# A change to a kernel

A Trainium2 kernel in raw Bass. Each change is traced through the code before it is run; then its result is given, and at the end why.

## The inputs

From the reference program:

~~~python
kernel_name = 'mk_seq_preln_d1_jaxref_r8_f4f777'
_drawn_inputs = setup_inputs
def setup_inputs(seed: int=0):
    np.random.seed(seed)
    _w = jnp.asarray
    def _L0_attn_setup():
        import jax, jax.numpy as jnp
        import numpy as np
        import math
        D = 128
        H = 16
        HEAD_D = D // H
        T = 256
        B = 4
        key = jax.random.key(seed)
        k1, k2, k3 = jax.random.split(key, 3)
        x = jax.random.normal(k1, (B, T, D), dtype=jnp.float32)
        w_attn = jax.random.normal(k2, (D, D + 2 * HEAD_D), dtype=jnp.float32) * (1.0 / math.sqrt(D))
        w_proj = jax.random.normal(k3, (D, D), dtype=jnp.float32) * (1.0 / math.sqrt(D))
        return {'x': x, 'w_attn': w_attn, 'w_proj': w_proj}
    _L0_attn_in = _L0_attn_setup()
    def _L0_ffn_setup():
        import jax, jax.numpy as jnp
        import numpy as np
        DIM = 128
        HEADS = 8
        NUM_EXPERTS = 8192
        NUM_KEYS = 32
        DIM_KEY = 64
        TOPK = 16
        def _rmsnorm(v, g):
            scale = jnp.sqrt(jnp.asarray(v.shape[-1], v.dtype))
            n = jnp.maximum(jnp.linalg.norm(v, axis=-1, keepdims=True), 1e-12)
            return v / n * g * scale
        key = jax.random.key(seed)
        ks = jax.random.split(key, 6)
        B, N = (2, 64)
        x = jax.random.normal(ks[0], (B, N, DIM), dtype=jnp.float32)
        gamma = jnp.ones((DIM,), dtype=jnp.float32)
        wq = jax.random.normal(ks[1], (2 * HEADS * DIM_KEY, DIM), dtype=jnp.float32) * 0.02
        keys = jax.random.normal(ks[2], (HEADS, NUM_KEYS, 2, DIM_KEY), dtype=jnp.float32) * 0.02
        table_down = jax.random.normal(ks[3], (NUM_EXPERTS, DIM), dtype=jnp.float32) * 0.02
        table_up = jax.random.normal(ks[4], (NUM_EXPERTS, DIM), dtype=jnp.float32) * 0.02
        return {'x': x, 'gamma': gamma, 'wq': wq, 'keys': keys, 'table_down': table_down, 'table_up': table_up}
    _L0_ffn_in = _L0_ffn_setup()
    _d = {'L0_attn_x': _L0_attn_in['x'], 'L0_attn_w_attn': _L0_attn_in['w_attn'], 'L0_attn_w_proj': _L0_attn_in['w_proj'], 'L0_ffn_gamma': _L0_ffn_in['gamma'], 'L0_ffn_wq': _L0_ffn_in['wq'], 'L0_ffn_keys': _L0_ffn_in['keys'], 'L0_ffn_table_down': _L0_ffn_in['table_down'], 'L0_ffn_table_up': _L0_ffn_in['table_up']}
    _x0 = _d['L0_attn_x']
    _d['L0_attn_x'] = jax.random.normal(jax.random.fold_in(jax.random.key(seed), 1), (16, 256, 128), dtype=_x0.dtype)
    del _x0
    return _d
def setup_inputs(seed=0):
    import zlib
    import numpy as np
    out = dict(_drawn_inputs(seed))
    spreads = {'L0_ffn_gamma': (1.0, 0.6)}
    factors = {'L0_ffn_wq': 8.0, 'L0_ffn_keys': 8.0, 'L0_ffn_table_down': 8.0, 'L0_ffn_table_up': 8.0}
    for name, (base, spread) in spreads.items():
        noise = np.random.default_rng([zlib.crc32(name.encode()), seed]).standard_normal(out[name].shape)
        drawn = base * np.exp(spread * noise) if base else spread * noise
        out[name] = jnp.asarray(drawn.astype(out[name].dtype))
    for name, factor in factors.items():
        out[name] = (out[name] * factor).astype(out[name].dtype)
    return out
~~~

## The kernel

This version passes the check below. Parts that the changes do not touch are left out, as marked.

~~~python
import concourse.bass as bass
from concourse import mybir
from contextlib import ExitStack
FP32 = mybir.dt.float32
BF16 = mybir.dt.bfloat16
FP16 = mybir.dt.float16
ALU = mybir.AluOpType
ACT = mybir.ActivationFunctionType
AX = mybir.AxisListType
P = 128
BATCHES, T, D = 16, 256, 128
TILES = T // P
# ... lines 13 to 32 left out
MAX_STEPS = 12
# ... lines 34 to 38 left out
def build(nc, x, w_attn, w_proj, gamma, wq, keys, down, up, consts, out):
    ctx = ExitStack()
    with ctx:
# ... lines 42 to 119 left out
        cut = sb("cut", [P, TILES, FH])
# ... lines 121 to 154 left out
        xhat_t_made = signal("xhat_t_made")
# ... lines 156 to 165 left out
        max_scores = signal("max_scores", MAX_STEPS)
        max_kept = signal("max_kept", MAX_STEPS)
        max_step = signal("max_step", 6)
        max_tp = signal("max_tp")
        max_t_made = signal("max_t_made")
        max_row_in = signal("max_row_in", 16)
        att_scores = signal("att_scores", MAX_STEPS)
        att_probs = signal("att_probs", MAX_STEPS)
# ... lines 174 to 234 left out
        def _(eng):
# ... lines 236 to 285 left out
            def place_max_row(b):
                value = held(eng, every(max_t_made, b))
                used = held(eng, at(att_scores, b, 0))
                eng.wait_ge(max_t_made, value)
# ... lines 290 to 460 left out
        def _(eng):
            def xhat_back(b):
# ... lines 463 to 465 left out
                eng.activation(xhat_t[:, :], misc[0][:, 0:T], ACT.Copy).then_inc(xhat_t_made, 1)
# ... lines 467 to 491 left out
            def max_scores_back(b, u):
                eng.wait_ge(max_scores, at(max_scores, b, u + 1))
                if u == 0 and later(b):
                    eng.wait_ge(max_step, at(max_step, b, 0))
                if u < 4:
                    dst = halves[0][:, 4 * u:4 * u + 4, 0, :]
                    src = att[u % 2][:, :].rearrange("p (h k) -> p h k", h=4)
                else:
                    dst = late_scores[:, 2 * (u - 4):2 * (u - 3), :].rearrange("p h k -> p (h k)")
                    src = att[u % 2][:, :]
                eng.activation(dst, src, ACT.Copy).then_inc(max_kept, 1)
            def max_back(b):
# ... lines 504 to 506 left out
                eng.activation(max_t[:, :], misc[0][0:H * TILES, 0:P], ACT.Copy).then_inc(max_t_made, 1)
# ... lines 508 to 516 left out
            def invert_sums(b):
                eng.wait_ge(av_made, every(av_made, b))
                if later(b):
                    eng.wait_ge(proj_made, at(proj_made, b, 0))
                eng.activation(y_t[:, :], misc[0][:, T:2 * T], ACT.Ln).then_inc(y_log, 1)
                eng.wait_ge(y_log, every(y_log, b))
                eng.activation(y_t[:, :], y_t[:, :], ACT.Exp, scale=-1.0).then_inc(y_inverse, 1)
# ... lines 524 to 538 left out
                    eng.wait_ge(piece_tp, at(piece_tp, b, 0))
                v = sim[:, j, :].rearrange("p (h k) -> p h k", h=FH)
                eng.activation(pieces[:, j, :, 0, :], v, ACT.Copy).then_inc(sim_high, 1)
            def pieces_back(b, j):
                eng.wait_ge(piece_tp, at(piece_tp, b, j + 1))
                if later(b):
                    eng.wait_ge(scores_made, at(scores_made, b, 0))
                eng.activation(pieces_t[:, j, :, :].rearrange("p h t -> p (h t)"),
                               misc[0][:, :].bitcast(FP16), ACT.Copy).then_inc(piece_t_made, 1)
            def activate(b, j):
                if j == 0:
                    eng.preload_act_table_set("gelu_and_others")
                eng.wait_ge(hidden, at(hidden, b, 2))
                eng.activation(act_t[:, :, j * P:(j + 1) * P], score[j][:, :].rearrange("p (c t) -> p c t", t=P),
                               ACT.Gelu).then_inc(act_made, 1)
                if j == 1:
                    eng.preload_act_table_set("natural_log_exp_and_others")
            def best_exp(b, j):
                eng.wait_ge(shifted_made, at(shifted_made, b, j + 1))
                if not later(b):
                    eng.wait_ge(unit_step, 6)
                eng.activation(exps[:, j, :, :].rearrange("p h k -> p (h k)"),
                               shifted[:, j, :, :].rearrange("p h k -> p (h k)"), ACT.Exp,
                               scale=unit[:, :]).then_inc(exps_made, 1)
            def log_sum(b, j):
                eng.wait_ge(total_made, at(total_made, b, j + 1))
                eng.activation(log_total[:, j, :], total[:, j, :], ACT.Ln).then_inc(log_made, 1)
            def pair_probs(b, j, h):
                g = j * FH + h
                if h == 0:
                    eng.wait_ge(lse_step, at(lse_step, b, j + 1))
                eng.wait_ge(scores_made, at(scores_made, b, g + 1))
                if later(b):
                    eng.wait_ge(acc_added, at(acc_added, b - 1, j * (FH - 1) + max(h, 1)))
                elif g == 0:
                    eng.wait_ge(setup_dve, 3)
                    eng.wait_ge(norms_made, 1)
                eng.activation(prob[:, g, :], score[g % BUFS][:, :], ACT.Exp, bias=neg_lse[:, j, h:h + 1],
                               scale=unit[:, :]).then_inc(prob_made, 1)
            def prologue():
                eng.preload_act_table_set("natural_log_exp_and_others")
                xhat_back(0)
                qk_high_piece(0)
                v_back(0)
                copy_v(0)
                qk_middle_piece(0)
                xhat_back(1)
                for u in range(MAX_STEPS):
                    max_scores_back(0, u)
                qk_high_piece(1)
                v_back(1)
                qk_middle_piece(1)
                max_back(0)
                for u in range(MAX_STEPS):
                    att_exp(0, u)
                xhat_back(2)
                invert_sums(0)
                for u in range(MAX_STEPS):
                    max_scores_back(1, u)
                xn_back(0)
                sim_back(0, 0)
                sim_back(0, 1)
                sim_high_piece(0, 0)
                sim_high_piece(0, 1)
                copy_v(1)
                qk_high_piece(2)
                v_back(2)
                qk_middle_piece(2)
                max_back(1)
            def iteration(i, d, f, a, m, p):
# ... lines 609 to 639 stand in the diff
                if f and not a:
                    activate(i, 0)
                    activate(i, 1)
                if f:
                    best_exp(i, 1)
                    pair_probs(i, 0, 0)
                    pair_probs(i, 0, 1)
                    log_sum(i, 1)
                if a:
                    sim_back(i + 1, 0)
                    sim_back(i + 1, 1)
                if f:
                    pair_probs(i, 0, 2)
                if a:
                    sim_high_piece(i + 1, 0)
                if f:
                    pair_probs(i, 0, 3)
                if a:
                    sim_high_piece(i + 1, 1)
                if p:
                    xhat_back(i + 3)
                if f:
                    pair_probs(i, 0, 4)
                if p:
                    qk_high_piece(i + 3)
                    v_back(i + 3)
                if f:
                    pair_probs(i, 0, 5)
                    pair_probs(i, 0, 6)
                if p:
                    qk_middle_piece(i + 3)
                if f:
                    pair_probs(i, 0, 7)
                if m:
                    max_back(i + 2)
                if f:
                    for h in range(FH):
                        pair_probs(i, 1, h)
            schedule(eng, prologue, iteration)
        @block.vector
        def _(eng):
            def ln1(b):
                eng.wait_ge(x_in, every(x_in, b))
                for j in range(TILES):
                    eng.bn_stats(stat1[:, j, :], xin[:, j, :]).then_inc(ln1_step, 1)
                value = held(eng, at(ln1_step, b, TILES))
                if later(b):
                    eng.wait_ge(setup_dve, 1)
                eng.wait_ge(ln1_step, value)
                for j in range(TILES):
                    eng.bn_aggr(mv1[:, j, :], stat1[:, j, :]).then_inc(ln1_step, 1)
                eng.wait_ge(ln1_step, at(ln1_step, b, 2 * TILES))
                if later(b):
                    eng.wait_ge(rstd1_made, at(rstd1_made, b, 0))
                eng.tensor_scalar(ln_tmp[:, :], mv1[:, :, 1], LN_EPS, None, ALU.add).then_inc(ln1_step, 1)
            def qk_remainder(b):
                eng.wait_ge(qk_high, every(qk_high, b))
                eng.wait_ge(qk_made, every(qk_made, b))
                if later(b):
                    eng.wait_ge(qk_low, at(qk_low, b, 0))
                eng.tensor_tensor(qk_rest[:, :], misc[1][:, :], qk_piece[:, 0, :],
                                  ALU.subtract).then_inc(qk_rest_made, 1)
            def fold_max(b, first, last):
                if first == 0:
                    eng.wait_ge(max_kept, every(max_kept, b))
                    eng.tensor_tensor(halves[0][:, :, 1, :], late_scores[:, :, 0:P], late_scores[:, :, P:T],
                                      ALU.max).then_inc(max_step, 1)
                for n in range(max(first, 1), min(last, 5)):
                    eng.wait_ge(max_step, at(max_step, b, n))
                    wide = halves[n - 1][:, :, :, :].rearrange("p h j k -> p (h j) k")
                    half = wide.shape[2] // 2
                    eng.tensor_tensor(halves[n][:, :, :, :].rearrange("p h j k -> p (h j) k"), wide[:, :, 0:half],
                                      wide[:, :, half:2 * half], ALU.max).then_inc(max_step, 1)
                if last < 6:
                    return
                eng.wait_ge(max_step, at(max_step, b, 5))
                if later(b):
                    eng.wait_ge(max_tp, at(max_tp, b, 0))
                eng.tensor_reduce(neg_max[:, :, :], halves[4][:, :, :, :], AX.X, ALU.max,
                                  negate=True).then_inc(max_step, 1)
# ... lines 720 to 789 left out
            def select_pairs(b, j):
                n = j * PAIR_STEPS
                value = held(eng, at(pair_step, b, n + len(NEAR_BLOCKS) + 1))
                eng.wait_ge(setup_dve, 1)
                eng.wait_ge(pair_step, value)
                n += SUM_STEPS
                for h in range(FH):
                    eng.max(best[:, j, h, 0:8], near[:, h, :]).then_inc(pair_step, 1)
                for half in range(2):
                    value = held(eng, at(pair_step, b, n + (half + 1) * FH // 2))
                    eng.wait_ge(setup_dve, 1)
                    eng.wait_ge(pair_step, value)
                    for h in range(half * FH // 2, (half + 1) * FH // 2):
                        eng.match_replace(cand[:, h, 0:NEAR], best[:, j, h, 0:8], near[:, h, :],
                                          LOWEST).then_inc(pair_step, 1)
                n += FH
                for half in range(2):
                    value = held(eng, at(pair_step, b, n + (half + 1) * FH // 2))
                    eng.wait_ge(setup_dve, 1)
                    eng.wait_ge(pair_step, value)
                    for h in range(half * FH // 2, (half + 1) * FH // 2):
                        eng.max(best[:, j, h, 8:16], cand[:, h, :]).then_inc(pair_step, 1)
                n += 2 * FH
                eng.wait_ge(pair_step, at(pair_step, b, n))
                first = best[:, j, :, 0:1]
                if j == 0:
                    first = misc[1][:, FH * 2 * RANKED:FH * (2 * RANKED + 1)].unsqueeze(2)
                    eng.tensor_copy(first, best[:, j, :, 0:1]).then_inc(first_placed, 1)
                    eng.wait_ge(first_placed, every(first_placed, b))
                eng.tensor_tensor(shifted[:, j, :, :], best[:, j, :, :], first.broadcast_to([P, FH, TOPK]),
                                  ALU.subtract).then_inc(shifted_made, 1)
# ... lines 821 to 829 left out
            def sum_best(b, j):
                eng.wait_ge(exps_made, at(exps_made, b, j + 1))
                eng.tensor_reduce(total[:, j, :], exps[:, j, :, :], AX.X, ALU.add).then_inc(total_made, 1)
            def log_sum_exp(b, j):
                if later(b):
                    eng.wait_ge(prob_made, at(prob_made, b, 0))
                eng.wait_ge(log_made, at(log_made, b, j + 1))
                eng.scalar_tensor_tensor(neg_lse[:, j, :], best[:, j, :, 0], neg_unit[:, :],
                                         log_total[:, j, :], ALU.mult, ALU.subtract).then_inc(lse_step, 1)
# ... lines 839 to 846 left out
                g = FH + h
                eng.wait_ge(prob_masked, at(prob_masked, BATCHES - 1, g + 1))
                if h == 1:
                    eng.wait_ge(acc_tp, at(acc_tp, BATCHES - 1, 0))
                else:
                    eng.wait_ge(late_added, h - 1)
                so_far = prob[:, FH, :] if h == 1 else acc[:, 1, :]
                eng.tensor_tensor(acc[:, 1, :], so_far, prob[:, g, :], ALU.add).then_inc(late_added, 1)
            def gate(b, j):
                eng.wait_ge(act_made, every(act_made, b))
                if later(b):
                    eng.wait_ge(down_made, at(down_made, b, 0))
                eng.wait_ge(acc_tp, at(acc_tp, b, j + 1))
                toks = slice(j * P, (j + 1) * P)
                eng.tensor_tensor(gated_t[:, :, toks], score[j][:, :].rearrange("p (c t) -> p c t", t=P),
                                  act_t[:, :, toks], ALU.mult).then_inc(gated, 1)
            def finish(b):
                eng.wait_ge(down_made, every(down_made, b))
                if isinstance(b, int) and b == BATCHES - 1:
                    residual = x2_kept
                    eng.wait_ge(x2_copied, every(x2_copied, b))
                else:
                    residual = x2_aged
                    eng.wait_ge(x2_moved, every(x2_moved, b))
                if later(b):
                    eng.wait_ge(out_stored, at(out_stored, b, 0))
                eng.tensor_tensor(fin[:, :, :].rearrange("p j d -> p (j d)"),
                                  residual[:, :, :].rearrange("p j d -> p (j d)"),
                                  misc[1][:, 0:TILES * D], ALU.add).then_inc(fin_made, 1)
            def prologue():
                for stack in (k_ahead, k_stack):
                    eng.memset(stack[:, :], 0.0).then_inc(stack_cleared, 1)
                for stack in (q_ahead, q_stack):
                    eng.memset(stack[:, :, :].rearrange("p h t -> p (h t)"), 0.0).then_inc(stack_cleared, 1)
                ln1(0)
                eng.wait_ge(consts_in, 16)
                eng.tensor_copy(cb[:, :], consts_f[:, 0:SEL]).then_inc(setup_dve, 1)
                eng.tensor_copy(ident_h[:, :], consts_f[:, 0:P]).then_inc(setup_dve, 1)
                eng.tensor_copy(sel[:, :], consts_f[:, SEL:SEL + EXPERTS]).then_inc(setup_dve, 1)
                qk_remainder(0)
                ln1(1)
                qk_remainder(1)
                fold_max(0, 0, 6)
                ln1(2)
                eng.wait_ge(wkey_made, 1)
                eng.tensor_scalar(wkey[:, :], score[0][:, BANK:2 * BANK], gam[:, 0:1], None,
                                  ALU.mult).then_inc(wkey_read, 1)
                eng.wait_ge(wkey_read, 1)
                eng.tensor_tensor(wkey_sq[:, :], wkey[:, :], wkey[:, :], ALU.mult).then_inc(unit_step, 1)
                eng.wait_ge(weights_in, 6 * 16)
                eng.tensor_scalar(wdt[:, :], wdt[:, :], gam[:, 0:1], None, ALU.mult).then_inc(setup_done, 1)
                eng.wait_ge(norms_made, 1)
                eng.tensor_reduce(unit[:, :], score[0][:, 0:BANK], AX.X, ALU.max).then_inc(unit_step, 1)
                eng.wait_ge(unit_step, 2)
                eng.tensor_scalar(unit[:, :], unit[:, :], 1e-30, D / SIM_PEAK ** 2, ALU.max,
                                  ALU.mult).then_inc(unit_step, 1)
                eng.wait_ge(unit_step, 4)
                eng.tensor_scalar(wkey[:, :], wkey[:, :], unit_inv[:, :], None, ALU.mult).then_inc(setup_done, 1)
                eng.reciprocal(unit[:, :], unit_inv[:, :]).then_inc(unit_step, 1)
                eng.wait_ge(unit_step, 5)
                eng.tensor_scalar(neg_unit[:, :], unit[:, :], -1.0, None, ALU.mult).then_inc(unit_step, 1)
                make_y(0)
                make_x2(0)
                fold_max(1, 0, 6)
                qk_remainder(2)
            def iteration(i, d, f, a, m, p):
                if f:
                    select_keys(i, 0)
                    select_keys(i, 1)
# ... lines 916 to 942 stand in the diff
                    log_sum_exp(i, 1)
                    mask(i, 0, 1)
                    mask(i, 0, 2)
                    mask(i, 0, 3)
                    mask(i, 0, 4)
                    mask(i, 0, 5)
                if p:
                    qk_remainder(i + 3)
                if f:
                    mask(i, 0, 6)
                    mask(i, 0, 7)
                    mask(i, 1, 0)
                    if not a:
                        mask(i, 1, 1)
                        add_late_head(1)
                    for h in range(1 if a else 2, FH):
                        mask(i, 1, h)
                        if not a:
                            add_late_head(h)
                        if d and h == 4:
                            finish(i - 1)
                elif d:
                    finish(i - 1)
            schedule(eng, prologue, iteration)
        @block.tensor
        def _(eng):
            def fold_keys():
                eng.wait_ge(weights_in, 6 * 16)
                for l in range(LISTS):
                    ins = eng.matmul(score[0][:, BANK + l * KEYS:BANK + (l + 1) * KEYS], wqs[:, l * D:(l + 1) * D],
                                     keyt[:, l * KEYS:(l + 1) * KEYS], start=True, stop=True)
                ins.then_inc(wkey_made, 1)
            def two_transposes(bank, src, sig):
                for j in range(TILES):
                    ins = eng.transpose(bank[:, j * P:(j + 1) * P], src[:, j, :], ident[:, :])
                ins.then_inc(sig, 1)
            def xhat_transpose(b, reader, of_batch):
                eng.wait_ge(xhat_made, every(xhat_made, b))
                eng.wait_ge(reader, every(reader, of_batch))
                two_transposes(misc[0], xhat, xhat_tp)
            def project_qkv(b, reader, of_batch):
                eng.wait_ge(xhat_t_made, every(xhat_t_made, b))
                eng.wait_ge(reader, every(reader, of_batch))
                eng.matmul(misc[1][:, 0:T], wa[:, 0:D], xhat_t[:, :], start=True, stop=True)
                eng.matmul(misc[1][:, T:2 * T], wa[:, 2 * HD:D + 2 * HD], xhat_t[:, :],
                           start=True, stop=True).then_inc(qk_made, 1)
                for j in range(TILES):
                    ins = eng.matmul(misc[0][:, j * HD:(j + 1) * HD], xhat_t[:, j * P:(j + 1) * P],
                                     wa[:, D + HD:D + 2 * HD], start=True, stop=True)
                ins.then_inc(v_made, 1)
            def scores_for_max(b, u):
                if u == 0:
                    if later(b):
                        eng.wait_ge(att_probs, at(att_probs, b, 0))
                    eng.wait_ge(ahead_in, every(ahead_in, b))
                elif u > 1:
                    eng.wait_ge(max_kept, at(max_kept, b, u - 1))
                bank = att[u % 2]
                nh, nk, h0, j = (4, P, 4 * u, 0) if u < 4 else (2, T, 2 * (u - 4), 1)
                for n in range(nh):
                    eng.matmul(bank[:, n * nk:(n + 1) * nk], q_ahead[:, h0 + n, j * P:(j + 1) * P],
                               k_ahead[:, 0:nk], start=n == 0, stop=False)
                late = bank[:, :].rearrange("p (n k) -> p n k", k=nk)[:, :, nk - P:nk]
                ins = eng.matmul(late, ident_bf, mask_q[:, 0:nh, :], start=False, stop=True)
                ins.then_inc(max_scores, 1)
            def max_transpose(b, reader, of_batch):
                eng.wait_ge(max_step, every(max_step, b))
                eng.wait_ge(reader, every(reader, of_batch))
                eng.transpose(misc[0][0:H * TILES, 0:P], neg_max[:, :, :].rearrange("p h j -> p (h j)"),
                              ident[:, :]).then_inc(max_tp, 1)
            def scores_for_probs(b, u):
                if u == 0:
                    eng.wait_ge(stack_in, every(stack_in, b))
                    eng.wait_ge(max_row_in, every(max_row_in, b))
                    if not later(b):
                        eng.wait_ge(ones_in, 16)
                    if isinstance(b, int) and b < 2:
                        eng.wait_ge(max_kept, every(max_kept, b))
                    else:
                        eng.wait_ge(prob_masked, at(prob_masked, b - 2, TILES * FH - 1))
                elif u > 1:
                    eng.wait_ge(att_probs, at(att_probs, b, u - 1))
                bank = att[u % 2]
                if u < 8:
                    nq, k, q = T, k_stack[:, 0:P], q_stack[:, 2 * u:2 * u + 2, :]
                else:
                    nq, k, q = P, k_stack[:, P:T], q_stack[:, 4 * (u - 8):4 * (u - 7), P:T]
# ... lines 1030 to 1043 stand in the diff
                            rows = misc[0][32 * g:32 * g + 32, n * T:(n + 1) * T]
                            if j == 0:
                                eng.matmul(rows, block, probs0[:, 4 * g + m, :], start=m + n == 0, stop=False)
# ... lines 1047 to 1053 stand in the diff
                eng.wait_ge(reader, every(reader, of_batch))
                for j in range(TILES):
                    ins = eng.matmul(misc[1][:, j * D:(j + 1) * D], y_t[:, j * P:(j + 1) * P], wp[:, :],
                                     start=True, stop=True)
                ins.then_inc(proj_made, 1)
            def xn_transpose(b, reader, of_batch):
                eng.wait_ge(xn_made, every(xn_made, b))
                eng.wait_ge(reader, every(reader, of_batch))
                two_transposes(misc[0], xn, xn_tp)
            def key_scores(b, j, reader, of_batch):
                eng.wait_ge(reader, every(reader, of_batch))
                eng.wait_ge(xn_t_made, every(xn_t_made, b))
                eng.matmul(misc[1 - j][:, :], xn_t[:, j * P:(j + 1) * P], wkey[:, :],
                           start=True, stop=True).then_inc(sim_made, 1)
            def hidden_units(b, j, chunks, source):
                if chunks[0] == 0:
                    if source is xn_kept:
                        eng.wait_ge(prob_masked, at(prob_masked, b, TILES * FH - 2 * j))
                        eng.wait_ge(xn_kept_in, every(xn_kept_in, b))
                    else:
                        eng.wait_ge(gated, at(gated, b - 1, j + 1))
                for c in chunks:
                    ins = eng.matmul(score[j][:, c * P:(c + 1) * P], wdt[:, c * P:(c + 1) * P],
                                     source[:, j * P:(j + 1) * P], start=True, stop=True)
                if chunks[-1] == CH - 1:
                    ins.then_inc(hidden, 1)
            def piece_transposes(b, j, reader, value):
                eng.wait_ge(sim_kept, every(sim_kept, b))
                eng.wait_ge(reader, value)
                eng.wait_ge(sim_low, at(sim_low, b, j + 1))
                dst = misc[0][:, :].bitcast(FP16)
                for h in range(FH):
                    ins = eng.transpose(dst[:, h * P:(h + 1) * P],
                                        pieces[:, j, h, :, :].rearrange("p s k -> p (s k)"), ident_h[:, :])
                ins.then_inc(piece_tp, 1)
            def pair_scores(b, j, h, a, m):
                g = j * FH + h
                if h == 0:
                    eng.wait_ge(piece_t_made, at(piece_t_made, b, j + 1))
                if g < 2 and not a:
                    eng.wait_ge(act_made, at(act_made, b, g + 1))
                elif g < 2:
                    if later(b):
                        eng.wait_ge(gated, at(gated, b - 1, g + 1))
                elif g == 2 and m:
                    eng.wait_ge(max_kept, every(max_kept, b + 2))
                elif g == 2 and a:
                    eng.wait_ge(att_probs, every(att_probs, b + 1))
                elif g == 2:
                    eng.wait_ge(prob_masked, at(prob_masked, b - 1, TILES * FH - 1))
                else:
                    eng.wait_ge(prob_masked, at(prob_masked, b, g - 2))
                for half in range(2):
                    cols = slice(half * BANK, (half + 1) * BANK)
                    ins = eng.matmul(score[g % BUFS][:, cols], pieces_t[:, j, h, :], sel[:, cols],
                                     start=True, stop=True)
                ins.then_inc(scores_made, 1)
            def acc_transposes(b, j):
                eng.wait_ge(prob_masked, every(prob_masked, b))
                eng.wait_ge(act_made, at(act_made, b, j + 1))
                if j == 1 and isinstance(b, int) and b == BATCHES - 1:
                    eng.wait_ge(late_added, FH - 1)
                else:
                    eng.wait_ge(acc_added, at(acc_added, b, (FH - 1) * (j + 1)))
                for c in range(CH):
                    ins = eng.transpose(score[j][:, c * P:(c + 1) * P], acc[:, j, c * P:(c + 1) * P], ident[:, :])
                ins.then_inc(acc_tp, 1)
            def expert_output(b, j, chunks, reader, of_batch):
                if j == 0 and chunks[0] == 0:
                    eng.wait_ge(reader, every(reader, of_batch))
                eng.wait_ge(gated, at(gated, b, j + 1))
                for c in chunks:
                    ins = eng.matmul(misc[1][:, j * D:(j + 1) * D], gated_t[:, c, j * P:(j + 1) * P],
                                     wu[:, c, :], start=c == 0, stop=c == CH - 1)
                if chunks[-1] == CH - 1:
                    ins.then_inc(down_made, 1)
            def keep_busy(bank, count):
                for _ in range(count):
                    eng.matmul(bank[:, 0:T], ident_h[:, :], sel[:, 0:T], start=True, stop=True)
            def prologue():
                eng.wait_ge(ident_in, 16)
                xhat_transpose(0, setup_pool, 0)
                eng.wait_ge(wa_in, 16)
                project_qkv(0, xhat_t_made, 0)
                xhat_transpose(1, v_next_made, 0)
                eng.wait_ge(setup_dve, 3)
                keep_busy(score[1], 40)
                for u in range(MAX_STEPS):
                    scores_for_max(0, u)
                project_qkv(1, qk_rest_made, 0)
                fold_keys()
                max_transpose(0, v_next_made, 1)
                keep_busy(score[1], 16)
                eng.wait_ge(unit_step, 1)
                eng.matmul(score[0][:, 0:BANK], all_ones[:, :], wkey_sq[:, :], start=True,
                           stop=True).then_inc(norms_made, 1)
# ... lines 1150 to 1157 stand in the diff
                eng.wait_ge(setup_done, 2)
                for u in range(4, MAX_STEPS):
                    scores_for_max(1, u)
                xn_transpose(0, y_t_made, 0)
                key_scores(0, 0, x2_made, 0)
                key_scores(0, 1, xn_t_made, 0)
                eng.wait_ge(sim_kept, every(sim_kept, 0))
                project_qkv(2, v_copied, 1)
                max_transpose(1, v_next_made, 2)
            def iteration(i, d, f, a, m, p):
                if a:
                    eng.wait_ge(max_t_made, every(max_t_made, i + 1))
                if a and d:
                    hidden_units(i - 1, 1, range(0, 4), xn_kept)
                for u in range(MAX_STEPS):
                    if a:
                        scores_for_probs(i + 1, u)
                    if d and f:
                        if u < 4 and a:
                            hidden_units(i - 1, 1, range(4 + u, 5 + u), xn_kept)
                        elif u >= 4 and a:
                            hidden_units(i - 1, 0, range(u - 4, u - 3), xn_kept)
# ... lines 1180 to 1193 stand in the diff
                    project_y(i + 1, y_t_made, i + 1)
                if f:
                    if a:
# ... lines 1197 to 1215 stand in the diff
                if f:
                    pair_scores(i, 0, 0, a, m)
                if a:
                    xn_transpose(i + 1, piece_t_made, i)
                    key_scores(i + 1, 0, x2_made, i + 1)
                    key_scores(i + 1, 1, xn_t_made, i + 1)
                if f:
                    pair_scores(i, 0, 1, a, m)
                    pair_scores(i, 0, 2, a, m)
                    pair_scores(i, 0, 3, a, m)
                if p:
                    xhat_transpose(i + 3, sim_kept, i + 1)
                if f:
                    pair_scores(i, 0, 4, a, m)
                if p:
                    project_qkv(i + 3, sim_kept, i + 1)
                if f:
                    pair_scores(i, 0, 5, a, m)
                    pair_scores(i, 0, 6, a, m)
                if p:
                    eng.wait_ge(v_next_made, every(v_next_made, i + 3))
                    keep_busy(misc[0], 2)
                if f:
                    pair_scores(i, 0, 7, a, m)
                if p:
                    keep_busy(misc[0], 2)
                if m:
                    if p:
                        max_transpose(i + 2, v_next_made, i + 3)
                    else:
                        max_transpose(i + 2, sim_kept, i + 1)
                if d:
                    if p:
                        reader, of_batch = qk_rest_made, i + 3
                    elif a:
                        reader, of_batch = sim_kept, i + 1
                    elif f:
                        reader, of_batch = piece_t_made, i
                    else:
                        reader, of_batch = fin_made, i - 2
                for n in range(4):
                    if f:
                        pair_scores(i, 1, n, a, m)
                    if d:
                        expert_output(i - 1, n // 2, range(4 * (n % 2), 4 * (n % 2) + 4), reader, of_batch)
                if m:
                    eng.wait_ge(max_t_made, every(max_t_made, i + 2))
                if f:
                    for h in range(4, FH):
                        pair_scores(i, 1, h, a, m)
                        if m:
                            keep_busy(misc[0], 4)
            schedule(eng, prologue, iteration)
def constants():
    import numpy as np
    eye = np.eye(P, dtype=np.float32)
    q, k = np.arange(P)[:, None], np.arange(P)[None, :]
    tri = np.where(k > q, np.float32(MASKED), np.float32(0))
    masks = [np.tile(tri, (1, 4)), np.tile(tri.T, (1, 4))]
    pair = np.arange(EXPERTS)
    spread = np.concatenate([(np.arange(KEYS)[:, None] == pair // KEYS),
                             (np.arange(KEYS)[:, None] == pair % KEYS)]).astype(np.float32)
    return np.hstack([eye] + masks + [np.ones((P, T), np.float32), np.vstack([spread, spread])])
def kernel(L0_attn_x, L0_attn_w_attn, L0_attn_w_proj, L0_ffn_gamma, L0_ffn_wq, L0_ffn_keys,
           L0_ffn_table_down, L0_ffn_table_up):
    import numpy as np
    import concourse.bacc as bacc
    from concourse.bass_utils import run_bass_kernel_spmd
    arrays = {
# ... lines 1285 to 1302 left out
~~~

## The check

Each version is built for the chip and then run in the instruction-level simulator with its race detector on. The run must end, and the outputs must be finite and agree with the reference within bounds. A version can fail by a data race, a semaphore race, a deadlock, NaN or inf, wrong values, a read of memory that it has not written, or a refusal by the build. The simulator fills memory that was never written with NaN and refuses most reads of bytes that still belong to an earlier tile.

## Change 1, to the kernel above

~~~diff
--- before.py
+++ after.py
@@ -609,31 +609,25 @@
                 if a:
                     for u in range(MAX_STEPS):
                         att_exp(i + 1, u)
+                if m:
+                    for u in range(9):
+                        max_scores_back(i + 2, u)
+                if f:
+                    best_exp(i, 0)
+                if m:
+                    for u in range(9, MAX_STEPS):
+                        max_scores_back(i + 2, u)
+                if a:
+                    invert_sums(i + 1)
+                if f:
+                    log_sum(i, 0)
                 if d and f:
                     activate(i - 1, 0)
                     activate(i - 1, 1)
-                if a:
-                    invert_sums(i + 1)
                 if m:
                     copy_v(i + 2)
-                    max_scores_back(i + 2, 0)
-                    max_scores_back(i + 2, 1)
-                if f:
-                    best_exp(i, 0)
-                if m:
-                    for u in range(2, 5):
-                        max_scores_back(i + 2, u)
                 if f:
                     pieces_back(i, 0)
-                if m:
-                    for u in range(5, 9):
-                        max_scores_back(i + 2, u)
-                if f:
-                    log_sum(i, 0)
-                if m:
-                    for u in range(9, MAX_STEPS):
-                        max_scores_back(i + 2, u)
-                if f:
                     pieces_back(i, 1)
                 if a:
                     xn_back(i + 1)
@@ -916,27 +910,26 @@
                     sum_pairs(i, 0)
                     select_pairs(i, 0)
                     sum_pairs(i, 1)
+                if f:
+                    sum_best(i, 0)
+                    select_pairs(i, 1)
                 if a:
                     make_y(i + 1)
-                if d:
-                    gate(i - 1, 0)
+                if m:
+                    fold_max(i + 2, 0, 2)
                 if a:
                     make_x2(i + 1)
                 if p:
                     ln1(i + 3)
                 if f:
-                    sum_best(i, 0)
-                    select_pairs(i, 1)
-                if d:
-                    gate(i - 1, 1)
-                if f:
                     log_sum_exp(i, 0)
                 if m:
-                    fold_max(i + 2, 0, 3)
+                    fold_max(i + 2, 2, 6)
+                if d:
+                    gate(i - 1, 0)
+                    gate(i - 1, 1)
                 if f:
                     sum_best(i, 1)
-                if m:
-                    fold_max(i + 2, 3, 6)
                 if f:
                     place_cut(i)
                     mask(i, 0, 0)
@@ -1030,14 +1023,14 @@
                 eng.matmul(bank[:, :], k, q, start=True, stop=False)
                 early = bank[:, :].rearrange("p (n t) -> p n t", t=nq)[:, :, 0:P]
                 eng.matmul(early, ident_bf, mask_t[:, 0:BANK // nq, :], start=False, stop=True).then_inc(att_scores, 1)
-            def weigh_values(b, j, reader, of_batch):
-                if j == 0:
+            def weigh_values(b, j, quads, reader, of_batch):
+                if j == 0 and quads[0] == 0:
                     eng.wait_ge(v_copied, every(v_copied, b))
                     eng.wait_ge(reader, every(reader, of_batch))
                     eng.wait_ge(att_probs, at(att_probs, b, 8))
-                else:
+                elif quads[0] == 0:
                     eng.wait_ge(att_probs, every(att_probs, b))
-                for m in range(4):
+                for m in quads:
                     for n in range(2):
                         for g in range(4):
                             block = (one_blocks[:, :] if n else v_blocks[:, j, :])[:, 32 * m:32 * m + 32]
@@ -1047,7 +1040,7 @@
                             else:
                                 ins = eng.matmul(rows[:, P:T], block, probs1[:, 4 * g + m, :], start=False,
                                                  stop=m + n == 4)
-                if j == 1:
+                if j == 1 and quads[-1] == 3:
                     ins.then_inc(av_made, 1)
             def project_y(b, reader, of_batch):
                 eng.wait_ge(y_t_made, every(y_t_made, b))
@@ -1150,8 +1143,8 @@
                 for u in range(MAX_STEPS):
                     scores_for_probs(0, u)
                 xhat_transpose(2, max_t_made, 0)
-                weigh_values(0, 0, xhat_t_made, 2)
-                weigh_values(0, 1, xhat_t_made, 2)
+                weigh_values(0, 0, range(4), xhat_t_made, 2)
+                weigh_values(0, 1, range(4), xhat_t_made, 2)
                 for u in range(4):
                     scores_for_max(1, u)
                 project_y(0, qk_rest_made, 1)
@@ -1180,14 +1173,17 @@
                 if d and f and not a:
                     hidden_units(i - 1, 1, range(CH), xn_kept)
                     hidden_units(i - 1, 0, range(CH), xn_kept)
-                if a:
-                    weigh_values(i + 1, 0, max_t_made, i + 1)
-                    weigh_values(i + 1, 1, max_t_made, i + 1)
-                if d:
-                    acc_transposes(i - 1, 0)
-                if m:
-                    scores_for_max(i + 2, 0)
-                    scores_for_max(i + 2, 1)
+                for n in range(6):
+                    if m:
+                        scores_for_max(i + 2, 2 * n)
+                    if m and n < 4:
+                        scores_for_max(i + 2, 2 * n + 1)
+                    if a and n < 4:
+                        weigh_values(i + 1, 0, range(n, n + 1), max_t_made, i + 1)
+                    elif a:
+                        weigh_values(i + 1, 1, range(2 * n - 8, 2 * n - 6), max_t_made, i + 1)
+                    if m and n >= 4:
+                        scores_for_max(i + 2, 2 * n + 1)
                 if a:
                     if f:
                         eng.wait_ge(pair_step, at(pair_step, i, PAIR_STEPS + SUM_STEPS))
@@ -1197,19 +1193,11 @@
                         piece_transposes(i, 0, y_t_made, every(y_t_made, i + 1))
                     else:
                         piece_transposes(i, 0, sim_kept, every(sim_kept, i))
-                if m:
-                    for u in range(2, 7):
-                        scores_for_max(i + 2, u)
+                if d:
+                    acc_transposes(i - 1, 0)
+                    acc_transposes(i - 1, 1)
                 if f:
                     piece_transposes(i, 1, piece_t_made, at(piece_t_made, i, 1))
-                if m:
-                    for u in range(7, 10):
-                        scores_for_max(i + 2, u)
-                if d:
-                    acc_transposes(i - 1, 1)
-                if m:
-                    for u in range(10, MAX_STEPS):
-                        scores_for_max(i + 2, u)
                 if f and not a:
                     hidden_units(i, 0, range(CH), xn_t)
                     hidden_units(i, 1, range(CH), xn_t)
~~~

### Trace

1. The diff, hunk by hunk.
 - ACT `iteration`: all twelve `max_scores_back(i + 2, u)` now follow `att_exp`, with `best_exp(i, 0)` after u=8. Then come `invert_sums`, `log_sum(i, 0)`, `activate`, `copy_v` and both `pieces_back`. Touched, among others: `halves`, `late_scores`, `exps`, `y_t`, `act_t`, `pieces_t`.
 - DVE `iteration`: `sum_best(i, 0)` and `select_pairs(i, 1)` move ahead of `make_y`. `fold_max` is cut at 2 instead of 3, and both `gate` calls move behind it.
 - PE `weigh_values`: new argument `quads`; the waits and the `av_made` increment become conditional.
 - PE prologue: `range(4)` is passed.
 - PE `iteration`: a six-trip loop interleaves `scores_for_max` with `weigh_values`; both `acc_transposes` now stand directly after `piece_transposes(i, 0, ...)`.

2. `weigh_values` calls. Trips n=0..3 pass j=0 with quads [0], [1], [2], [3]. Trip n=4 passes j=1 with `range(0, 2)`, and n=5 with `range(2, 4)`. Every m occurs once per j. The j=0 waits sit at n=0 and the j=1 wait at n=4. `if j == 1 and quads[-1] == 3:` fires only at n=5, where `ins` has been assigned, so `av_made` rises once per batch. The prologue's `range(4)` meets both conditions for j=1.

3. Does splitting the accumulation disturb it? `start=m + n == 0` occurs only at j=0, m=0, n=0, once for each 32-row quadrant g. The Trainium skill's PSUM page says such a start clears the bank's bits on the written quadrants only, and that later writes without it overwrite clear bits and add to set ones. The n=1 columns T:2T are therefore overwritten first and added to later, as required. Between the pieces PE writes only `att[...]`. Its next `misc[0]` write is `piece_transposes(i, 0, y_t_made, ...)`, after the last piece, so no second start reaches that bank.

4. `scores_for_max` order. n=0: 0,1; n=1: 2,3; n=2: 4,5; n=3: 6,7; n=4: 8, weigh, 9; n=5: 10, weigh, 11. All twelve occur in order. At u=0 it waits `att_probs` for all of batch i+1, so both att banks have been read by `att_exp`. At u=7 it waits `max_kept` at 6, so u=5, the last user of att[1], has been copied. With a and not m (i=14) only the weigh calls remain, and without a the loop is empty.

5. Can ACT and PE wait on each other there? ACT runs `max_scores_back` u=0..8, each needing only `max_scores` u+1. PE's u=8 needs `max_kept` 7. The weigh pieces between need `v_copied`, `max_t_made` and `att_probs` of i+1, all increments that precede in ACT order. `max_scores_back(…, 0)` also waits `max_step, at(max_step, b, 0)`, the folds of batch i+1, finished in the previous DVE iteration (or in the prologue for i=0). That loop closes.

6. `best_exp(i, 0)` needs `shifted_made` 1 from `select_pairs(i, 0)`, which precedes `sum_best(i, 0)` on DVE. DVE then waits `exps_made` 1 ahead of `make_y`. That makes `make_y(i + 1)` depend on PE reaching u=8 of batch i+2, hence on `ahead_in`. The increment of `ahead_in` is in omitted lines; the projection of i+2 was issued in iteration i-1 or the prologue. On the printed queues nothing before u=8 waits on `make_y`.

7. Next link: `invert_sums(i + 1)` waits `av_made`, issued at n=5 between u=10 and u=11. ACT drains u=9..11 first, and u=11 needs only `max_kept` 10, supplied by u=9. `make_y` then supplies `y_t_made` for `project_y` and for `piece_transposes(i, 0, ...)`. No cycle appears.

8. Do late gates deadlock `pair_scores(i, 0, 0)`, which waits `gated` of i-1? Before `gate(i - 1, 0)` DVE needs `max_kept` (complete), `proj_made` through `make_x2`, `log_made` 1, and `max_tp` of i+1. `log_sum(i, 0)` precedes `activate` on ACT and needs only `total_made` 1, already passed by DVE. The gate needs `act_made` and `acc_tp`. `activate` needs `hidden` of i-1, which PE issued inside the `scores_for_probs` loop. `acc_transposes` precede `pair_scores`. `piece_transposes(i, 1, ...)` between them needs `pieces_back(i, 0)`, behind `copy_v`; neither printed body waits on this gate, though the body of `copy_v` is left out.

9. Data hazards of the moved gate. `act_t` is rewritten by the next `activate`, which has no `gated` wait. The hidden units it waits for follow, in PE order, `pair_scores` g=0,1 that waited `gated` of the preceding batch. At i=15, `hidden_units(i, ..., xn_t)` itself has `eng.wait_ge(gated, at(gated, b - 1, j + 1))`, and `gate(14, …)` stands before `sum_best(15, 1)`, whose `best_exp` follows `activate(15, …)`. Both the ordering and the deadlock question close.

10. `score[0]`/`score[1]`: hidden results are read by `activate` before `acc_transposes`, which keeps `eng.wait_ge(act_made, at(act_made, b, j + 1))`. Two consecutive transposes use different j, hence different score tiles, and `pair_scores` g<2 waits `gated` 1 and 2. No bank overlap.

11. `misc[1]`: in `select_pairs(i, 0)` the `first` columns are written and read before `make_y` in DVE order, and `project_y` waits `y_t_made` of i+1. For j=1 `first` stays in SBUF, so moving `select_pairs(i, 1)` adds no PSUM access. Its near-block waits on `pair_step` travel inside the function, and the `sum_pairs(i, 1)` it follows is unchanged in order.

12. `misc[0]`: ACT `Ln` reads columns T:2T after `av_made`; the body of `make_y` is omitted, and `y_log`/`y_inverse` still order the visible part.

13. `fold_max(…, 0, 2)` emits the first step and n=1; `fold_max(…, 2, 6)` emits n=2,3,4 and the reduce. That is 2 + 4 = 6 `max_step` increments, matching `signal("max_step", 6)`, and n=2 waits value 2.

14. Other reuse. `exps[:, 0]` and `total[:, 0]` are protected by the exps/total/log waits in DVE order. `neg_lse` keeps its `prob_made` wait. `y_t` keeps `proj_made`. Activation sets: the `Ln`/`Exp` of `invert_sums` and `log_sum` now run before the gelu preload, under the set that `activate(…, 1)` restores. The end iteration (d only) runs `acc_transposes(15, …)` then gates, with `activate(15, …)` done in iteration 15.

15. Weighing. No fault follows from the printed lines. The riskiest access is the reuse of `act_t` and the score tiles under the delayed gates, closed by `pair_scores`' wait on `gated`. The riskiest new dependency is `make_y` standing behind `ahead_in`, whose producer is omitted. The forecast is a pass, with a deadlock through omitted queues or a hidden alias as the residue.

Verdict before the run: it passes the check (chance of passing: 80 in 100).

### Result

The version passed the check. It also gave the right result on a Trainium2 chip.

## Why change 1 passed

A near version deadlocked:

~~~text
DeadlockException: Deadlock detected!
simulate(): machine quiescent with 42 timeline(s) still parked — deadlock:
  core 0 I-1674: parked on SemWait { wait: SyncWait { sync_type: semaphore, id: 157, ant_name: Some("hidden"), wait_mode: sem_ge_imm, wait_value: Some(32), wait_reg: None }, receive_overhead_ns: 8 }
  core 0 I-3090: parked on SemWait { wait: SyncWait { sync_type: semaphore, id: 166, ant_name: Some("exps_made"), wait_mode: sem_ge_imm, wait_value: Some(32), wait_reg: None }, receive_overhead_ns: 7 }
[cut]
~~~

From that version to this one:

~~~diff
--- before.py
+++ after.py
@@ -928,8 +928,7 @@
                 if d:
                     gate(i - 1, 0)
+                    gate(i - 1, 1)
                 if f:
                     sum_best(i, 1)
-                if d:
-                    gate(i - 1, 1)
                 if f:
                     place_cut(i)
~~~

The easiest break is the last iteration with f, i=15 (f and d, not a). There ACT runs `activate(i, 0)` and `activate(i, 1)` for batch 15 before `best_exp(i, 1)`, and each `activate` waits `hidden` at 2·15+2 = 32. PE produces those in `hidden_units(i, …, xn_t)`, whose j=1 call first runs `eng.wait_ge(gated, at(gated, b - 1, j + 1))`: it needs `gate(14, 1)`. DVE's `sum_best(i, 1)` waits `exps_made` 32, which `best_exp(15, 1)` supplies.

So `gate(14, 1)` must stand before `sum_best(15, 1)` in DVE order. The passing code has it so: `gate(i - 1, 1)` directly follows `gate(i - 1, 0)`, ahead of `sum_best(i, 1)`. Its own inputs, `activate(14, …)` and `acc_transposes(14, …)`, come earlier on ACT and PE.

The near version put that gate behind `sum_best(i, 1)`. Its message shows both visible ends: I-1674 parked on `hidden` 32 (likely `activate(15, 0)`) and I-3090 on `exps_made` 32 (likely `sum_best(15, 1)`). PE's wait on `gated` is not in the printed part; it is inferred from the code. The rule, that each engine's queue stops at an unmet wait, is in the code's waits and agrees with the message.

The trace in hindsight. Step 9 decided it: its last sentences state the i=15 order of `gate(14, …)`, `sum_best(15, 1)`, `best_exp` and `activate(15, …)`, the very chain the near version broke. Step 15 still named `act_t` and the score tiles as riskiest.

Four statements fail at i=15. Step 8, "`pair_scores(i, 0, 0)`, which waits `gated` of i-1", and step 10, "`pair_scores` g<2 waits `gated` 1 and 2": without a, the wait is `act_made` of batch i, and `hidden_units(15, …)` carries the `gated` wait. Step 8, "which PE issued inside the `scores_for_probs` loop": at i=15 those calls stand after it. Step 15, "closed by `pair_scores`' wait on `gated`", repeats the error of steps 8 and 10: for `act_t` and the score tiles at i=15 the closing wait is the one in `hidden_units(15, …)`.

Steps 6, 8 and 12 rested partly on omitted bodies (`ahead_in`'s producer, `copy_v`, `make_y`); the passing run settles the deadlock doubts in the simulator.

To carry over. When a consumer is moved later in one engine's queue, trace the last iterations under their own flags: here the `not a` branch adds a `gated` wait on PE, so `gate(i - 1, 1)` must precede the DVE wait on `exps_made` in `sum_best(i, 1)`.
